# A change to a kernel

A Trainium2 kernel in raw Bass. Each change is traced through the code before it is run; then its result is given, and at the end why.

## The inputs

From the reference program:

~~~python
kernel_name = 'mk_prb_d1_jaxref_r4_515a58'
~~~

The reference program's inputs, by name, type and shape:

~~~text
L0_attn_hidden_states: float32 [1, 2048, 512]
L0_attn_w_qkv: float32 [1536, 512]
L0_attn_w_o: float32 [512, 512]
L0_ffn_gate_W_packed: int32 [4096, 256]
L0_ffn_gate_scales: float32 [4096, 16]
L0_ffn_up_W_packed: int32 [4096, 256]
L0_ffn_up_scales: float32 [4096, 16]
L0_ffn_down_W_packed: int32 [512, 2048]
L0_ffn_down_scales: float32 [512, 128]
~~~

## The kernel

This version passes the check below. Parts that the changes do not touch are left out, as marked.

~~~python
import numpy as np
import concourse.bass as bass
from concourse import mybir
from contextlib import ExitStack
F32 = mybir.dt.float32
F32R = mybir.dt.float32r
BF16 = mybir.dt.bfloat16
F16 = mybir.dt.float16
I32 = mybir.dt.int32
ALU = mybir.AluOpType
ACT = mybir.ActivationFunctionType
AX = mybir.AxisListType
P = 128
S = 2048
H = 512
NH = 16
D = H // NH
MLP = 4096
KT = H // P
TT = S // P
W = 512
TC = S // W
EPS = 1e-5
MASKED = -float(2 ** 100)
NO_MAX = -3.0e38
# ... lines 26 to 30 left out
def norm_and_project(nc, x, wqkv_t, qk_scratch, v_scratch, xn_lo_scratch, xn_hi, xn_lo):
    LOADS = 4
    PER = TT // LOADS
    UNITS_QK = 2 * KT * TC
    UNITS = UNITS_QK + TT
    SLOTS = 4
    with ExitStack() as ctx:
        def sb(name, shape, dt):
            return ctx.enter_context(nc.sbuf_tensor(name, shape, dt))
        def sem(name):
            return ctx.enter_context(nc.semaphore(name))
# ... lines 42 to 45 left out
        ident = sb("ident1", [P, P], F32)
# ... lines 47 to 72 left out
        stored = [sem(f"stored{i}") for i in range(SLOTS)]
# ... lines 74 to 76 left out
        def _(sp):
# ... lines 78 to 87 left out
            for u in range(UNITS):
                sp.wait_ge(hi_made, u + 1)
                if u < UNITS_QK:
                    sp.wait_ge(lo_made, u + 1)
                    ot, tc = divmod(u, TC)
                    rows = slice((ot % KT) * P, (ot % KT + 1) * P)
# ... lines 94 to 107 left out
        def _(pool):
            nc.gpsimd.memset(ident[:, :], 0.0).then_inc(ident_made, 1)
            pool.wait_ge(ident_made, 1)
            nc.gpsimd.affine_select(out=ident[:, :], in_=ident[:, :], compare_op=ALU.not_equal, fill=1.0,
                                    base=0, pattern=[[-1, P]], channel_multiplier=1).then_inc(ident_made, 1)
        @block.scalar
        def _(act):
            def root(i):
                act.wait_ge(stats_made, (2 * PER + 1) * (i + 1))
                cols = slice(i * PER, (i + 1) * PER)
# ... lines 118 to 131 left out
            for u in range(UNITS):
# ... lines 133 to 138 left out
                else:
# ... lines 140 to 142 left out
                    nc.scalar.activation(out_v[:, tt % 2, :], pj[:, u % SLOTS, :], ACT.Copy).then_inc(hi_made, 1)
        @block.vector
        def _(dve):
            def norm(i):
                n = (2 * PER + 1) * i
                cols = slice(i * PER, (i + 1) * PER)
# ... lines 149 to 151 left out
                for k, tt in enumerate(range(i * PER, (i + 1) * PER)):
# ... lines 153 to 155 left out
                nc.vector.tensor_scalar(var_eps[:, cols], mean_var[:, cols, 1], EPS, None,
                                        ALU.add).then_inc(stats_made, 1)
                dve.wait_ge(std_made, i + 1)
                nc.vector.reciprocal(rstd[:, cols], std[:, cols]).then_inc(rstd_made, 1)
                dve.wait_ge(rstd_made, i + 1)
                for tt in range(i * PER, (i + 1) * PER):
                    nc.vector.tensor_scalar(x_sb[:, tt, :], x_sb[:, tt, :], mean_var[:, tt, 0:1],
                                            rstd[:, tt:tt + 1], ALU.subtract, ALU.mult).then_inc(xn_made, 1)
            norm(0)
            for i in range(LOADS):
                if i + 1 < LOADS:
                    norm(i + 1)
                if i > 0:
                    dve.wait_ge(w_hi_made, i)
                    cols = slice((i - 1) * H, i * H)
                    nc.vector.tensor_tensor(w_lo[:, :, cols], w_sb[:, :, cols], w_hi[:, :, cols].bitcast(F32),
                                            ALU.subtract).then_inc(w_lo_made, 1)
                for tt in range(i * PER, (i + 1) * PER):
                    dve.wait_ge(xn_hi_made, tt + 1)
                    cols = slice(tt * P, (tt + 1) * P)
                    nc.vector.tensor_tensor(xn_lo[:, :, cols],
                                            pt[:, tt % 2, :].rearrange("p (k t) -> p k t", k=KT),
                                            xn_hi[:, :, cols].bitcast(F32), ALU.subtract).then_inc(xn_lo_made, 1)
            for u in range(UNITS_QK):
                dve.wait_ge(hi_made, u + 1)
                nc.vector.tensor_tensor(out_lo[:, u % SLOTS, :], pj[:, u % SLOTS, :],
                                        out_hi[:, u % SLOTS, :].bitcast(F32), ALU.subtract).then_inc(lo_made, 1)
        @block.tensor
        def _(pe):
            pe.wait_ge(ident_made, 2)
            for tt in range(TT):
# ... lines 187 to 189 left out
                for kt in range(KT):
                    par, half = divmod(kt, 2)
                    first = 2 * P * half + par
                    last = nc.tensor.transpose(pt[:, tt % 2, kt * P:(kt + 1) * P],
                                               x_sb[:, tt, first:first + 2 * P - 1:2], ident[:, :])
                last.then_inc(transposed, 1)
            pe.wait_ge(xn_lo_made, TT)
            for u in range(UNITS):
                if u % (KT * TC) == 0:
                    pe.wait_ge(w_lo_made, u // (KT * TC) + 1)
                if u >= SLOTS:
                    if u - SLOTS < UNITS_QK:
                        pe.wait_ge(lo_made, u - SLOTS + 1)
                    else:
                        pe.wait_ge(hi_made, u - SLOTS + 1)
                for kt in range(KT):
                    if u < UNITS_QK:
                        ot, tc = divmod(u, TC)
                        o, t = slice(ot * P, (ot + 1) * P), slice(tc * W, (tc + 1) * W)
                        last = mm3(nc, pj[:, u % SLOTS, :], w_hi[:, kt, o], w_lo[:, kt, o],
                                   xn_hi[:, kt, t], xn_lo[:, kt, t], kt == 0, kt == KT - 1)
                    else:
                        tt = u - UNITS_QK
                        o, t = slice(2 * H, 3 * H), slice(tt * P, (tt + 1) * P)
                        last = mm3(nc, pj[:, u % SLOTS, :], xn_hi[:, kt, t], xn_lo[:, kt, t],
# ... lines 215 to 619 stand in the diff
    CHUNKS = MLP // CN
    PAIR = 2
    ROUND = PAIR * TC
    NB = 8
    REP = P // NB
    GELU_A = 0.044715
    GELU_B = 0.7978845608028654
    CODE_SCALE = float(2 ** 14)
    with ExitStack() as ctx:
        acc = acc[:, :].rearrange("p (k t) -> p k t", k=KT)
        def sb(name, shape, dt):
            return ctx.enter_context(nc.sbuf_tensor(name, shape, dt))
        def sem(name):
            return ctx.enter_context(nc.semaphore(name))
        packed = [sb("packed", [P, 3, W], I32)[:, :, :], wo_sb[:, 0:3, :].bitcast(I32)]
# ... lines 635 to 637 left out
        pair = sb("pair", [P, W], I32)
# ... lines 639 to 659 left out
        loaded = [sem(f"ffn_loaded{i}") for i in range(2)]
# ... lines 661 to 677 left out
        def load_chunk(sp, c, par):
            cols = bass.ds(c * CN, CN)
            for m, pk in enumerate((gate_p, up_p)):
                sp.dma_start(packed[par][:, m, :].rearrange("p (k n) -> p k n", k=2),
                             pk[:, cols].rearrange("(k p) n -> p k n", p=P)).then_inc(loaded[par], 16)
            sp.dma_start(packed[par][:, 2, :], down_p[bass.ds(c * P, P), :]).then_inc(loaded[par], 16)
            for b in range(NB):
                rows = slice(b * REP, (b + 1) * REP)
                sp.dma_start(scales[par][rows, :, :].rearrange("p m (k n) -> p m k n", k=2),
                             gate_up_s[:, :, b, cols].partition_broadcast(REP)).then_inc(loaded[par], 16)
                sp.dma_start(down_scales[par][rows, :], down_s[bass.ds(c * NB + b, 1), :].rearrange("a h -> (a h)")
                             .partition_broadcast(REP)).then_inc(loaded[par], 16)
        LOADED = 16 * (3 + 2 * NB)
        @block.sync
        def _(sp):
            load_chunk(sp, 0, 0)
            for tc in range(TC):
                for half in range(2):
                    if tc >= 2:
                        sp.wait_ge(wo_added, 2 * (tc - 2) + half + 1)
                    rows = slice(half * 2 * P, (half + 1) * 2 * P)
# ... lines 699 to 718 left out
        def steps(eng, body):
# ... lines 720 to 727 left out
        def _(act):
            def hi_weights(c, par, m, first=False):
# ... lines 730 to 732 left out
                nc.scalar.activation(w_hi[par][:, m, :, :], weight[:, :, :], ACT.Copy,
                                     scale=CODE_SCALE).then_inc(weight_hi, 1)
# ... lines 735 to 745 left out
            def body(i, j, final, no_weights):
                if not no_weights:
                    c, par, _ = next_chunk(i, j)
# ... lines 749 to 758 left out
        def _(pool):
# ... lines 760 to 772 left out
        def _(dve):
# ... lines 774 to 892 left out
def layer(nc, x, x_t, wqkv_t, wo_t, gate_p, up_p, gate_up_s, down_p, down_s, out_t):
    qk_scratch = nc.dram_tensor("qk_scratch", (2, 2, H, S), F32).ap()
    v_scratch = nc.dram_tensor("v_scratch", (S, NH, D), F32).ap()
    sum_scratch = nc.dram_tensor("sum_scratch", (NH, S), F32).ap()
    rsum_scratch = nc.dram_tensor("rsum_scratch", (NH, S), F32).ap()
    xn_lo_scratch = nc.dram_tensor("xn_lo_scratch", (P, KT, S), F32).ap()
    with nc.sbuf_tensor("xn_hi", [P, KT, S], F32R) as xn_hi:
        with nc.sbuf_tensor("xn_lo_made", [P, KT, S], F32R) as xn_lo:
            norm_and_project(nc, x, wqkv_t, qk_scratch, v_scratch, xn_lo_scratch, xn_hi, xn_lo)
        with (nc.sbuf_tensor("acc", [P, KT * S], F32) as acc,
# ... lines 903 to 907 left out
def kernel(**inputs):
# ... lines 909 to 930 left out
    for name, v in laid.items():
        v = _np.ascontiguousarray(v)
        arrays[f"in_{name}"] = v
        args.append(nc.dram_tensor(f"in_{name}", v.shape, _mybir.dt.from_np(v.dtype), kind="ExternalInput").ap())
    args.append(nc.dram_tensor("out_t", (H, S), _mybir.dt.float32, kind="ExternalOutput").ap())
# ... lines 936 to 938 left out
~~~

## The check

Each version is built for the chip and then run in the instruction-level simulator with its race detector on. The run must end, and the outputs must be finite and agree with the reference within bounds. A version can fail by a data race, a semaphore race, a deadlock, NaN or inf, wrong values, a read of memory that it has not written, or a refusal by the build. The simulator fills memory that was never written with NaN and refuses most reads of bytes that still belong to an earlier tile. The race detector takes semaphore waits and drains, with what follows from them, as order. Queue order serves between TensorE's matmuls and transposes, except in the row-tile case below; on another engine it does not order a compute instruction's write after an earlier compute instruction's read, whatever the distance. It also counts as data races, when nothing orders them, two engines on one PSUM bank and 32-partition quadrant, reads included; two matmuls from different row tiles of one tiling mode into one bank and quadrant; and two Pool instructions in which different Q7 cores both read or both write the same 16 partitions, the cores being counted from each operand's start partition. A wait on an engine's compute instruction covers its earlier compute instructions. Most reads of SBUF or PSUM bytes last written under another tensor's name are refused, padding included.

## Change 1, to the kernel above

~~~diff
--- before.py
+++ after.py
@@ -215,405 +215,406 @@
                                    w_hi[:, kt, o], w_lo[:, kt, o], kt == 0, kt == KT - 1)
                 last.then_inc(projected, 1)
 def attention(nc, qk_scratch, v_scratch, sum_scratch, rsum_scratch, wo_t, wo_sb, attn_t):
-    GROUP = 4
+    PAIRS = NH // 2
+    PB = 2
     ROWS = 3 * D
-    VW = D + 1
-    CAP = W
-    QK_BUFS = GROUP
-    V_BUFS = 2
+    VW = 2 * D
+    ONE = D + 1
     E_BUFS = 4
     LEAD = 2
-    UNITS = [(i, k, min(CAP, P * (i + 1) - k)) for i in range(TT) for k in range(0, P * (i + 1), CAP)]
+    STEPS = [(qc, kt, max(0, kt * P - qc * W)) for qc in range(TC) for kt in range(4 * qc + 4)]
+    NS = len(STEPS)
+    NSTEP = PAIRS * NS
+    ND = NSTEP // 2
+    CHUNK_END = {s: STEPS[s][0] for s in range(NS) if s + 1 == NS or STEPS[s + 1][0] != STEPS[s][0]}
+    CHUNK_START = [next(s for s in range(NS) if STEPS[s][0] == qc) for qc in range(TC)]
+    DIAG = [kt >= 4 * qc for qc, kt, _ in STEPS]
+    UNITS = [(a, i, b, min(W, P * (i + 1) - b * W))
+             for r in range(TC) for i in range(4 * r, 4 * r + 4) for b in range(r + 1) for a in range(2)]
     NU = len(UNITS)
-    STEPS = [(qc, pair, 0 if pair < 2 * qc + 1 else W // 2) for qc in range(TC) for pair in range(2 * qc + 2)]
-    NS = len(STEPS)
-    ND = NS // 2
-    LAST = [s for s in range(NS) if s + 1 == NS or STEPS[s + 1][0] != STEPS[s][0]]
-    CHAIN = 3 * NS // 4
-    BESIDE = {s: [] for s in range(NS)}
-    for u in range(NU):
-        ahead_, s_ = divmod(CHAIN + u * NS // NU, NS)
-        BESIDE[s_].append((2 - ahead_, u))
-    NORMALISE = {(j, s): [] for j in range(GROUP) for s in range(NS)}
-    for n in range(2 * TC):
-        NORMALISE[GROUP - 2, CHAIN + 1 + n // 2].append((n // TC, n % TC, False))
-    for n in range(2 * TC):
-        NORMALISE[GROUP - 1, n + 8].append((2 + n // TC, n % TC, False))
-    for qc in range(TC - 1):
-        NORMALISE[GROUP - 1, LAST[qc] + 5].append((NH // GROUP - 1, qc, True))
+    UNITS_TO = [sum(1 for a, i, b, w in UNITS if i < 4 * r + 4) for r in range(TC)]
+    NUNIT = PAIRS * NU
+    MASKED_UNITS = [n for n in range(NUNIT) if UNITS[n % NU][2] == UNITS[n % NU][1] // 4]
+    FIRST = UNITS_TO[1]
+    DOUBLES_AHEAD = 12
+    unit_end, done = [], FIRST
+    for d in range(ND):
+        done = min(NUNIT, max(done + 4, min(done + 6, 4 * (d + 1) + 4 * DOUBLES_AHEAD)))
+        unit_end.append(done)
+    def units_of(d):
+        return list(range(unit_end[d - 1] if d else FIRST, unit_end[d]))
+    def doubles_with_batch(p, r):
+        last = p * NU + UNITS_TO[r]
+        return -1 if last <= FIRST else next(d for d in range(ND) if unit_end[d] >= last)
+    BATCHES = {d: [] for d in range(-1, ND)}
+    TURNS = {d: [] for d in range(-1, ND)}
+    for p in range(PAIRS):
+        for r in range(TC):
+            BATCHES[doubles_with_batch(p, r)].append((p, r))
+            for a in range(2):
+                first = p * NS + CHUNK_START[r] - LEAD
+                due = first // 2 - 1 - (1 if r else 0)
+                if r < 2:
+                    due = p * NS // 2 - 4 + r
+                TURNS[max(-1, due)].append((p, r, a))
+    turn_index = {}
+    for d in range(-1, ND):
+        for t in TURNS[d]:
+            turn_index[t] = len(turn_index)
     with ExitStack() as ctx:
         def sb(name, shape, dt):
             return ctx.enter_context(nc.sbuf_tensor(name, shape, dt))
         def sem(name):
             return ctx.enter_context(nc.semaphore(name))
-        q_stack = [sb(f"q_stack{i}", [P, S], F32R) for i in range(QK_BUFS)]
-        k_stack = [sb(f"k_stack{i}", [P, S], F32R) for i in range(QK_BUFS)]
-        v_stack = [sb(f"v_stack{i}", [P, TT, VW], F32) for i in range(V_BUFS)]
+        q_stack = [[sb(f"q_stack{i}{a}", [P, S], F32R) for a in range(2)] for i in range(PB)]
+        k_stack = [[sb(f"k_stack{i}{a}", [P, S], F32R) for a in range(2)] for i in range(PB)]
+        v_stack = [sb(f"v_stack{i}", [P, TT, 2, VW], F32) for i in range(PB)]
         e_sb = sb("e_sb", [P, E_BUFS, 2, W], F32)
-        half_sum = sb("half_sum", [VW, 2, W], F32)
-        denom = sb("denom", [1, 2, W], F32)
+        o_sb = sb("o_sb", [P, 2, W], F32)
         recip = sb("recip", [P, W], F32)
-        COMPACT = 3 * D
-        compact, rcompact = recip[0:COMPACT, 0:W // 2], recip[0:COMPACT, W // 2:]
-        max_part = sb("max_part", [P, TT, TC], F32)
-        row_max = sb("row_max", [P, TT], F32)
-        rest1 = sb("rest1", [P, TT], F32)
-        rest2 = sb("rest2", [P, TT], F32)
-        max_cols = sb("max_cols", [P, TT, P], BF16)
+        rsum_rows = sb("rsum_rows", [P, S], F32)
+        compact = sb("compact", [P, 2 * S // P], F32)
+        rcompact = sb("rcompact", [P, 2 * S // P], F32)
+        max_part = sb("max_part", [P, 2, TT, TC], F32)
+        row_max = sb("row_max", [P, 2, TT], F32)
+        rest1 = sb("rest1", [P, 2, TT], F32)
+        rest2 = sb("rest2", [P, 2, TT], F32)
+        max_cols = sb("max_cols", [P, 2, TT, D], BF16)
         ident = sb("ident_bf", [P, P], BF16)
-        mask_q = sb("mask_q", [P, P], BF16)
-        mask_k = sb("mask_k", [P, 2 * P], BF16)
+        mask_k = sb("mask_k", [P, P], BF16)
+        score_mask = sb("score_mask", [P, W], F32)
+        masked_scores = sb("masked_scores", [P, 2, W], F32)
         p_st = ctx.enter_context(nc.psum_tensor("p_st", [P, 2, 2, W], F32))
         p_s = ctx.enter_context(nc.psum_tensor("p_s", [P, 2, W], F32))
         p_o = ctx.enter_context(nc.psum_tensor("p_o", [P, 2, W], F32))
         consts = sem("consts")
-        minus_one = sem("minus_one")
-        qk_loaded = [sem(f"qk_loaded{i}") for i in range(QK_BUFS)]
-        v_loaded = [sem(f"v_loaded{i}") for i in range(V_BUFS)]
+        filled = sem("filled")
+        o_cleared = sem("o_cleared")
+        qk_loaded = [[sem(f"qk_loaded{i}{a}") for a in range(2)] for i in range(PB)]
+        v_loaded = [sem(f"v_loaded{i}") for i in range(PB)]
         scored = sem("scored")
         maxed = sem("maxed")
-        max_step = sem("max_step")
+        row_maxed = sem("row_maxed")
+        split_step = sem("split_step")
         max_split = sem("max_split")
         max_turned = sem("max_turned")
         max_rows = sem("max_rows")
         st_ready = sem("st_ready")
         exp_done = sem("exp_done")
         pv_done = sem("pv_done")
-        half_copied = sem("half_copied")
-        denom_made = sem("denom_made")
-        o_free = sem("o_free")
-        rows_loaded = [sem(f"rows_loaded{g}") for g in range(NH // GROUP)]
-        last_rows = [sem(f"last_rows{qc}") for qc in range(TC)]
+        o_copied = sem("o_copied")
+        o_stored = [sem(f"o_stored{i}") for i in range(2)]
         sums_loaded = sem("sums_loaded")
         sums_inverted = sem("sums_inverted")
         rsums_out = sem("rsums_out")
+        rows_loaded = sem("rows_loaded")
+        normalised = sem("normalised")
         inverted = sem("inverted")
-        normalised = sem("normalised")
+        divided = sem("divided")
         wo_loaded = sem("wo_loaded")
-        sums_out = [sem(f"sums_out{i}") for i in range(2)]
         block = ctx.enter_context(nc.Block())
-        NC = 6
-        def load_qk(sp, h, par):
-            rows = bass.ds(h * D, D)
-            for strip, part in enumerate((0, 0, 1)):
-                sp.dma_start(q_stack[par][strip * D:(strip + 1) * D, :].bitcast(F32),
-                             qk_scratch[0, part, rows, :]).then_inc(qk_loaded[par], 16)
-            for strip, part in enumerate((0, 1, 0)):
-                sp.dma_start(k_stack[par][strip * D:(strip + 1) * D, :].bitcast(F32),
-                             qk_scratch[1, part, rows, :]).then_inc(qk_loaded[par], 16)
-        sum_rows = [t[:, :].bitcast(F32) for t in (q_stack[0], k_stack[0], q_stack[1], k_stack[1])]
-        def load_row(sp, scratch, h, loaded, cols=slice(0, S)):
-            sp.dma_start(sum_rows[h // GROUP][h % GROUP * D:(h % GROUP + 1) * D, cols],
-                         scratch[h, cols].partition_broadcast(D)).then_inc(loaded, 16)
-        def load_v(sp, h, par):
-            sp.dma_start(v_stack[par][:, :, 0:D],
-                         v_scratch[:, bass.ds(h, 1), :].rearrange("(t p) a d -> p t (a d)", p=P)
-                         ).then_inc(v_loaded[par], 16)
+        NC = 4
+        NF = 2 * 2 * PB + PB
+        def attn_rows(p, a, qc):
+            cols = slice((p // 2) * S + qc * W, (p // 2) * S + (qc + 1) * W)
+            return attn_t[(2 * (p % 2) + a) * D:(2 * (p % 2) + a + 1) * D, cols]
+        def turn_bank(r):
+            return 1 if r == 3 else 0
+        def load_pair(sp, p):
+            for a in range(2):
+                rows = slice((2 * p + a) * D, (2 * p + a + 1) * D)
+                for strip, (q_part, k_part) in enumerate(((0, 0), (0, 1), (1, 0))):
+                    to = slice(strip * D, (strip + 1) * D)
+                    sp.dma_start(q_stack[p % PB][a][to, :].bitcast(F32),
+                                 qk_scratch[0, q_part, rows, :]).then_inc(qk_loaded[p % PB][a], 16)
+                    sp.dma_start(k_stack[p % PB][a][to, :].bitcast(F32),
+                                 qk_scratch[1, k_part, rows, :]).then_inc(qk_loaded[p % PB][a], 16)
+        def load_v(sp, p):
+            for a in range(2):
+                sp.dma_start(v_stack[p % PB][:, :, a, 0:D],
+                             v_scratch[:, 2 * p + a, :].rearrange("(t p) d -> p t d", p=P)
+                             ).then_inc(v_loaded[p % PB], 16)
         @block.sync
         def _(sp):
-            load_qk(sp, 0, 0)
-            load_v(sp, 0, 0)
-            for h in range(1, QK_BUFS - 1):
-                load_qk(sp, h, h)
+            load_pair(sp, 0)
+            load_v(sp, 0)
+            load_pair(sp, 1)
+            load_v(sp, 1)
             sp.dma_start(wo_sb[:, :, :], wo_t.rearrange("(k p) o -> p k o", p=P)).then_inc(wo_loaded, 16)
-            def invert_sums(h, heads):
-                n = 1 if h else 0
-                for sums in sums_out:
-                    sp.wait_ge(sums, 16 * (TC // 2 * (h + heads) + 1))
-                sp.dma_start(compact[:, 0:heads * S // COMPACT],
-                             sum_scratch[h:h + heads, :].rearrange("h (a b) -> (h a) b", b=heads * S // COMPACT)
+            def store_chunk(p, qc):
+                c = p * TC + qc
+                sp.wait_ge(o_copied, c + 1)
+                for a in range(2):
+                    rows = 2 * a * D
+                    sp.dma_start(attn_rows(p, a, qc), o_sb[rows:rows + D, c % 2, :]).then_inc(o_stored[c % 2], 16)
+                    sp.dma_start(sum_scratch[2 * p + a:2 * p + a + 1, qc * W:(qc + 1) * W],
+                                 o_sb[rows + D:rows + ONE, c % 2, :]).then_inc(o_stored[c % 2], 16)
+            def load_sums(p):
+                for stored in o_stored:
+                    sp.wait_ge(stored, 64 * (p + 1) * (TC // 2))
+                if p:
+                    sp.wait_ge(sums_inverted, p)
+                sp.dma_start(compact[:, :], sum_scratch[2 * p:2 * p + 2, :].rearrange("h (a b) -> (h a) b", b=2 * S // P)
                              ).then_inc(sums_loaded, 16)
-                sp.wait_ge(sums_inverted, n + 1)
-                sp.dma_start(rsum_scratch[h:h + heads, :].rearrange("h (a b) -> (h a) b", b=heads * S // COMPACT),
-                             rcompact[:, 0:heads * S // COMPACT]).then_inc(rsums_out, 16)
-                sp.wait_ge(rsums_out, 16 * (n + 1))
-            def rows_for_normalisation(j):
-                if j == 1:
-                    invert_sums(0, 3 * GROUP)
-                    for h in range(2 * GROUP):
-                        load_row(sp, rsum_scratch, h, rows_loaded[h // GROUP])
-                elif j == 2:
-                    for h in range(2 * GROUP, 3 * GROUP):
-                        load_row(sp, rsum_scratch, h, rows_loaded[2])
-                else:
-                    invert_sums(3 * GROUP, GROUP - 1)
-                    for h in range(3 * GROUP, NH - 1):
-                        load_row(sp, rsum_scratch, h, rows_loaded[3])
-            def group(g, last):
-                for j in range(GROUP):
-                    h = g * GROUP + j
-                    sp.wait_ge(pv_done, h * NS + E_BUFS)
-                    if not (last and j + QK_BUFS - 1 >= GROUP):
-                        load_qk(sp, h + QK_BUFS - 1, (j + QK_BUFS - 1) % QK_BUFS)
-                    if not (last and j + 1 >= GROUP):
-                        load_v(sp, h + 1, (j + 1) % V_BUFS)
-                    for qc in range(TC):
-                        sp.wait_ge(denom_made, h * TC + qc + 3)
-                        sp.dma_start(sum_scratch[bass.ds(h, 1), qc * W:(qc + 1) * W],
-                                     denom[:, qc % 2, :]).then_inc(sums_out[qc % 2], 16)
-                        if last and qc == 0 and j > 0:
-                            rows_for_normalisation(j)
-                        if last and j == GROUP - 1:
-                            sp.wait_ge(sums_out[qc % 2], 16 * (h * (TC // 2) + qc // 2 + 2))
-                            load_row(sp, sum_scratch, h, last_rows[qc], slice(qc * W, (qc + 1) * W))
-            sp.sem_inc(sums_out[0], 16)
-            sp.sem_inc(sums_out[1], 16)
-            with sp.Fori(0, NH // GROUP - 1) as g:
-                group(g, False)
-            group(NH // GROUP - 1, True)
+            def load_reciprocals(p):
+                sp.wait_ge(sums_inverted, p + 1)
+                sp.dma_start(rsum_scratch[2 * p:2 * p + 2, :].rearrange("h (a b) -> (h a) b", b=2 * S // P),
+                             rcompact[:, :]).then_inc(rsums_out, 16)
+                sp.wait_ge(rsums_out, 16 * (p + 1))
+                if p >= 2:
+                    sp.wait_ge(normalised, TC * (p - 1))
+                for a in range(2):
+                    rows = (2 * (p % 2) + a) * D
+                    sp.dma_start(rsum_rows[rows:rows + D, :],
+                                 rsum_scratch[2 * p + a, :].partition_broadcast(D)).then_inc(rows_loaded, 16)
+            for p in range(PAIRS):
+                if 0 < p < PAIRS - 1:
+                    sp.wait_ge(st_ready, p * NS)
+                    load_pair(sp, p + 1)
+                    sp.wait_ge(pv_done, p * NS)
+                    load_v(sp, p + 1)
+                if p > 0:
+                    store_chunk(p - 1, TC - 1)
+                    load_sums(p - 1)
+                    load_reciprocals(p - 1)
+                if p < PAIRS - 1:
+                    for qc in range(TC - 1):
+                        store_chunk(p, qc)
             sp.wait_ge(wo_loaded, 16)
-        def ahead(g, j, s, steps, last):
-            dj, s = divmod(s + steps, NS)
-            if last and j + dj >= GROUP:
-                return None
-            return g * GROUP + j + dj, (j + dj) % GROUP, s
         @block.gpsimd
         def _(pool):
             nc.gpsimd.memset(ident[:, :], 0.0).then_inc(consts, 1)
-            nc.gpsimd.memset(mask_q[:, :], 0.0).then_inc(consts, 1)
-            nc.gpsimd.memset(mask_k[:, 0:P], MASKED).then_inc(consts, 1)
-            nc.gpsimd.memset(mask_k[:, P:], 0.0).then_inc(consts, 1)
-            nc.gpsimd.memset(max_cols[:, :, :], 0.0).then_inc(consts, 1)
-            nc.gpsimd.memset(max_part[:, :, :], NO_MAX).then_inc(consts, 1)
+            nc.gpsimd.memset(score_mask[:, :], 0.0).then_inc(consts, 1)
+            nc.gpsimd.memset(mask_k[:, :], 0.0).then_inc(consts, 1)
+            nc.gpsimd.memset(max_cols[:, :, :, :], 0.0).then_inc(consts, 1)
             pool.wait_ge(consts, NC)
             nc.gpsimd.affine_select(out=ident[:, :], in_=ident[:, :], compare_op=ALU.not_equal, fill=1.0,
                                     base=0, pattern=[[-1, P]], channel_multiplier=1).then_inc(consts, 1)
-            nc.gpsimd.affine_select(out=mask_q[:, :], in_=mask_q[:, :], compare_op=ALU.is_ge, fill=MASKED,
-                                    base=0, pattern=[[-1, P]], channel_multiplier=1).then_inc(consts, 1)
-            nc.gpsimd.affine_select(out=mask_k[:, P:], in_=mask_k[:, P:], compare_op=ALU.is_ge, fill=MASKED,
+            nc.gpsimd.affine_select(out=score_mask[:, W - P:], in_=score_mask[:, W - P:], compare_op=ALU.is_ge,
+                                    fill=MASKED, base=0, pattern=[[-1, P]], channel_multiplier=1).then_inc(consts, 1)
+            nc.gpsimd.affine_select(out=mask_k[:, :], in_=mask_k[:, :], compare_op=ALU.is_ge, fill=MASKED,
                                     base=0, pattern=[[1, P]], channel_multiplier=-1).then_inc(consts, 1)
             pool.wait_ge(consts, NC + 3)
-            for n, k in enumerate(k_stack):
-                nc.gpsimd.memset(k[ROWS:P, :].bitcast(F32), 0.0).then_inc(minus_one, 1)
-                pool.wait_ge(minus_one, 2 * n + 1)
-                nc.gpsimd.memset(k[ROWS:ROWS + 3, :].bitcast(F32), -1.0).then_inc(minus_one, 1)
-                pool.wait_ge(minus_one, 2 * n + 2)
-            for v in v_stack:
-                nc.gpsimd.memset(v[:, :, D:VW], 1.0).then_inc(minus_one, 1)
+            n = 0
+            for i in range(PB):
+                for k in k_stack[i]:
+                    nc.gpsimd.memset(k[ROWS:P, :].bitcast(F32), 0.0).then_inc(filled, 1)
+                    pool.wait_ge(filled, n + 1)
+                    nc.gpsimd.memset(k[ROWS:ROWS + 3, :].bitcast(F32), -1.0).then_inc(filled, 1)
+                    pool.wait_ge(filled, n + 2)
+                    n += 2
+                nc.gpsimd.memset(v_stack[i][:, :, :, D:VW], 1.0).then_inc(filled, 1)
+                n += 1
+                pool.wait_ge(filled, n)
+            def split(p, r):
+                n = p * TC + r
+                tiles = slice(4 * r, 4 * r + 4)
+                pool.wait_ge(row_maxed, n + 1)
+                if p:
+                    pool.wait_ge(max_turned, turn_index[p - 1, r, 1] + 1)
+                nc.gpsimd.tensor_copy(max_cols[:, :, tiles, 0], row_max[:, :, tiles]).then_inc(split_step, 1)
+                pool.wait_ge(split_step, 4 * n + 1)
+                nc.gpsimd.tensor_tensor(rest1[:, :, tiles], row_max[:, :, tiles], max_cols[:, :, tiles, 0],
+                                        ALU.subtract).then_inc(split_step, 1)
+                pool.wait_ge(split_step, 4 * n + 2)
+                nc.gpsimd.tensor_copy(max_cols[:, :, tiles, 1], rest1[:, :, tiles]).then_inc(split_step, 1)
+                pool.wait_ge(split_step, 4 * n + 3)
+                nc.gpsimd.tensor_tensor(rest2[:, :, tiles], rest1[:, :, tiles], max_cols[:, :, tiles, 1],
+                                        ALU.subtract).then_inc(split_step, 1)
+                pool.wait_ge(split_step, 4 * n + 4)
+                nc.gpsimd.tensor_copy(max_cols[:, :, tiles, 2], rest2[:, :, tiles]).then_inc(max_split, 1)
+            def normalise(p, qc):
+                rows = slice(2 * (p % 2) * D, (2 * (p % 2) + 2) * D)
+                here = attn_t[rows, (p // 2) * S + qc * W:(p // 2) * S + (qc + 1) * W]
+                pool.wait_ge(rows_loaded, 32 * (p + 1))
+                nc.gpsimd.tensor_tensor(here, here, rsum_rows[rows, qc * W:(qc + 1) * W],
+                                        ALU.mult).then_inc(normalised, 1)
+            for p, r in BATCHES[-1]:
+                split(p, r)
+            for d in range(ND):
+                for p, r in BATCHES[d]:
+                    split(p, r)
+                p, s = divmod(2 * d, NS)
+                if p and s in (14, 16, 26, 28):
+                    normalise(p - 1, {14: 0, 16: 1, 26: 2, 28: 3}[s])
         @block.scalar
         def _(act):
-            def max_row(h, par, r):
-                act.wait_ge(max_turned, h * TC + r + 1)
-                nc.scalar.activation(q_stack[par][ROWS:P, r * W:(r + 1) * W], p_o[ROWS:P, 0, :],
+            def max_row(p, r, a):
+                act.wait_ge(max_turned, turn_index[p, r, a] + 1)
+                nc.scalar.activation(q_stack[p % PB][a][ROWS:P, r * W:(r + 1) * W], p_o[ROWS:P, turn_bank(r), :],
                                      ACT.Copy).then_inc(max_rows, 1)
-            def exps(h, s):
-                qc, pair, q0 = STEPS[s]
-                w = W - q0
-                act.wait_ge(st_ready, h * NS + s + 1)
-                act.wait_ge(pv_done, h * NS + s + 1)
-                nc.scalar.activation(e_sb[:, s % E_BUFS, :, 0:w], p_st[:, s % 2, :, 0:w], ACT.Exp,
+            def exps(g):
+                w = W - STEPS[g % NS][2]
+                act.wait_ge(st_ready, g + 1)
+                if g >= E_BUFS:
+                    act.wait_ge(pv_done, g - E_BUFS + 1)
+                nc.scalar.activation(e_sb[:, g % E_BUFS, :, 0:w], p_st[:, g % 2, :, 0:w], ACT.Exp,
                                      scale=SCALE).then_inc(exp_done, 1)
-            def copy_half(h, s):
-                qc = STEPS[s][0]
-                act.wait_ge(pv_done, h * NS + s + 1 + E_BUFS)
-                nc.scalar.activation(half_sum[:, qc % 2, :], p_o[0:VW, qc % 2, :],
-                                     ACT.Copy).then_inc(half_copied, 1)
-            act.sem_inc(exp_done, 2)
-            for r in range(TC):
-                max_row(0, 0, r)
-            for s in range(LEAD):
-                exps(0, s)
-            def group(g, last):
-                for j in range(GROUP):
-                    h = g * GROUP + j
-                    final = last and j == GROUP - 1
-                    for d in range(ND):
-                        for s in (2 * d, 2 * d + 1):
-                            if (at := ahead(g, j, s, LEAD, last)) is not None:
-                                exps(at[0], at[2])
-                        if d >= ND - 2 and not final:
-                            for r in (2 * (d - ND + 2), 2 * (d - ND + 2) + 1):
-                                max_row(h + 1, (j + 1) % QK_BUFS, r)
-                        if 2 * d + 1 in LAST:
-                            copy_half(h, 2 * d + 1)
-            with act.Fori(0, NH // GROUP - 1) as g:
-                group(g, False)
-            group(NH // GROUP - 1, True)
+            def copy_out(p, qc):
+                c = p * TC + qc
+                act.wait_ge(pv_done, p * NS + CHUNK_START[qc] + 4 * (qc + 1))
+                if c >= 2:
+                    act.wait_ge(o_stored[c % 2], 64 * (c // 2))
+                nc.scalar.activation(o_sb[0:VW + ONE, c % 2, :], p_o[0:VW + ONE, qc % 2, :],
+                                     ACT.Copy).then_inc(o_copied, 1)
+            for t in TURNS[-1]:
+                max_row(*t)
+            for g in range(LEAD):
+                exps(g)
+            for d in range(ND):
+                p, s = divmod(2 * d - 1, NS)
+                if d and s in CHUNK_END:
+                    if p < PAIRS - 1:
+                        copy_out(p, CHUNK_END[s])
+                for g in (2 * d + LEAD, 2 * d + LEAD + 1):
+                    if g < NSTEP:
+                        exps(g)
+                for t in TURNS[d]:
+                    max_row(*t)
         @block.vector
         def _(dve):
-            dve.wait_ge(consts, NC)
-            dve.sem_inc(o_free, 2)
-            dve.sem_inc(denom_made, 2)
-            def unit_max(h, u):
-                i, k, w = UNITS[u]
-                dve.wait_ge(scored, h * NU + u + 1)
-                nc.vector.reduce_max(max_part[:, i, k // CAP:k // CAP + 1],
-                                     p_s[:, u % 2, 0:w], AX.X).then_inc(maxed, 1)
-            def split_max(h, first=False):
-                dve.wait_ge(maxed, (h + 1) * NU + 2)
-                if not first:
-                    dve.wait_ge(max_turned, h * TC)
-                nc.vector.reduce_max(row_max[:, :], max_part[:, :, :], AX.X).then_inc(max_step, 1)
-                dve.wait_ge(max_step, h * 5 + 1)
-                nc.vector.tensor_copy(max_cols[:, :, ROWS], row_max[:, :]).then_inc(max_step, 1)
-                dve.wait_ge(max_step, h * 5 + 2)
-                nc.vector.tensor_tensor(rest1[:, :], row_max[:, :], max_cols[:, :, ROWS],
-                                        ALU.subtract).then_inc(max_step, 1)
-                dve.wait_ge(max_step, h * 5 + 3)
-                nc.vector.tensor_copy(max_cols[:, :, ROWS + 1], rest1[:, :]).then_inc(max_step, 1)
-                dve.wait_ge(max_step, h * 5 + 4)
-                nc.vector.tensor_tensor(rest2[:, :], rest1[:, :], max_cols[:, :, ROWS + 1],
-                                        ALU.subtract).then_inc(max_step, 1)
-                dve.wait_ge(max_step, h * 5 + 5)
-                nc.vector.tensor_copy(max_cols[:, :, ROWS + 2], rest2[:, :]).then_inc(max_split, 1)
-            def add_halves(g, h, j, qc):
-                dve.wait_ge(half_copied, h * TC + qc + 1)
-                nc.vector.tensor_tensor(attn_t[j * D:(j + 1) * D, bass.ds(g * S + qc * W, W)],
-                                        p_o[2 * D:3 * D, qc % 2, :], half_sum[0:D, qc % 2, :],
-                                        ALU.add).then_inc(o_free, 1)
-                dve.wait_ge(sums_out[qc % 2], (h * 2 + qc // 2 + 1) * 16)
-                nc.vector.tensor_tensor(denom[:, qc % 2, :], p_o[3 * D:3 * D + 1, qc % 2, :],
-                                        half_sum[D:VW, qc % 2, :], ALU.add).then_inc(denom_made, 1)
-            for u in range(NU):
-                unit_max(0, u)
-            split_max(0, first=True)
-            for s in range(CHAIN, NS):
-                for heads, u in BESIDE[s]:
-                    unit_max(heads - 1, u)
-            def invert_compact(n, heads):
-                dve.wait_ge(sums_loaded, 16 * (n + 1))
-                if n:
-                    dve.wait_ge(rsums_out, 16 * n)
-                cols = slice(0, heads * S // COMPACT)
-                nc.vector.reciprocal(rcompact[:, cols], compact[:, cols]).then_inc(sums_inverted, 1)
-            def normalise(g, qc, last_head):
-                cols = slice(qc * W, (qc + 1) * W)
-                heads = slice(0, P) if g < NH // GROUP - 1 else slice(P - D, P) if last_head else slice(0, P - D)
-                factor = sum_rows[g][heads, cols]
-                if last_head:
-                    dve.wait_ge(last_rows[qc], 16)
-                    if qc:
-                        dve.wait_ge(normalised, qc)
-                    nc.vector.reciprocal(recip[heads, :], factor).then_inc(inverted, 1)
-                    factor = recip[heads, :]
-                    dve.wait_ge(inverted, qc + 1)
-                    dve.wait_ge(o_free, (NH - 1) * TC + qc + 3)
+            nc.vector.memset(p_o[:, :, :], 0.0).then_inc(o_cleared, 1)
+            dve.wait_ge(consts, NC + 3)
+            def unit_max(n):
+                a, i, b, w = UNITS[n % NU]
+                part = max_part[:, a, i, b:b + 1]
+                dve.wait_ge(scored, n + 1)
+                if b == i // 4:
+                    m = MASKED_UNITS.index(n)
+                    if m >= 2:
+                        dve.wait_ge(maxed, MASKED_UNITS[m - 2] + 1)
+                    nc.vector.tensor_tensor_reduce(out=masked_scores[:, m % 2, 0:w], in0=p_s[:, n % 2, 0:w],
+                                                   in1=score_mask[:, W - w:], scale=1.0, scalar=NO_MAX, op0=ALU.add,
+                                                   op1=ALU.max, accum_out=part).then_inc(maxed, 1)
                 else:
-                    dve.wait_ge(rows_loaded[g], 16 * min(GROUP, NH - 1 - g * GROUP))
-                chunk = attn_t[heads, g * S + qc * W:g * S + (qc + 1) * W]
-                last = nc.vector.tensor_tensor(chunk, chunk, factor, ALU.mult)
-                if last_head:
-                    last.then_inc(normalised, 1)
-            def group(g, last):
-                for j in range(GROUP):
-                    h = g * GROUP + j
-                    for s in range(NS):
-                        if last and (j, s) in ((1, 6), (GROUP - 1, 6)):
-                            invert_compact(j // 2, 3 * GROUP if j == 1 else GROUP - 1)
-                        if last:
-                            for piece in NORMALISE[j, s]:
-                                normalise(*piece)
-                        if s == CHAIN and not (last and j + 1 >= GROUP):
-                            split_max(h + 1)
-                        for heads, u in BESIDE[s]:
-                            if not (last and j + heads >= GROUP):
-                                unit_max(h + heads, u)
-                        if s - 2 in LAST:
-                            add_halves(g, h, j, STEPS[s - 2][0])
-                    add_halves(g, h, j, TC - 1)
-                if last:
-                    normalise(g, TC - 1, True)
-            with dve.Fori(0, NH // GROUP - 1) as g:
-                group(g, False)
-            group(NH // GROUP - 1, True)
+                    nc.vector.reduce_max(part, p_s[:, n % 2, 0:w], AX.X).then_inc(maxed, 1)
+            def join_parts(p, r):
+                tiles = slice(4 * r, 4 * r + 4)
+                dve.wait_ge(maxed, p * NU + UNITS_TO[r])
+                if p:
+                    dve.wait_ge(max_split, (p - 1) * TC + r + 1)
+                nc.vector.reduce_max(row_max[:, :, tiles], max_part[:, :, tiles, 0:r + 1], AX.X).then_inc(row_maxed, 1)
+            def invert_sums(p):
+                dve.wait_ge(sums_loaded, 16 * (p + 1))
+                if p:
+                    dve.wait_ge(rsums_out, 16 * p)
+                nc.vector.reciprocal(rcompact[:, :], compact[:, :]).then_inc(sums_inverted, 1)
+            def divide(qc):
+                p = PAIRS - 1
+                dve.wait_ge(pv_done, p * NS + CHUNK_START[qc] + 4 * (qc + 1))
+                if qc:
+                    dve.wait_ge(divided, 2 * qc)
+                nc.vector.reciprocal(recip[:, :], p_o[:, qc % 2, :]).then_inc(inverted, 1)
+                dve.wait_ge(inverted, qc + 1)
+                for a in range(2):
+                    rows = 2 * a * D
+                    nc.vector.tensor_tensor(attn_rows(p, a, qc), p_o[rows:rows + D, qc % 2, :],
+                                            recip[rows + D:rows + VW, :], ALU.mult).then_inc(divided, 1)
+            for n in range(FIRST):
+                unit_max(n)
+                for p, r in BATCHES[-1]:
+                    if n + 1 == UNITS_TO[r]:
+                        join_parts(p, r)
+            for d in range(ND):
+                p, s = divmod(2 * d - 1, NS)
+                if p == PAIRS - 1 and s in CHUNK_END:
+                    divide(CHUNK_END[s])
+                if p and s == 7:
+                    invert_sums(p - 1)
+                for n in units_of(d):
+                    unit_max(n)
+                for p, r in BATCHES[d]:
+                    join_parts(p, r)
+            divide(TC - 1)
         @block.tensor
         def _(pe):
-            pe.sem_inc(pv_done, E_BUFS)
+            def scores(n):
+                p, u = divmod(n, NU)
+                a, i, b, w = UNITS[u]
+                if u < 2:
+                    pe.wait_ge(qk_loaded[p % PB][a], 96 * (p // PB + 1))
+                if n >= 2:
+                    pe.wait_ge(maxed, n - 1)
+                nc.tensor.matmul(p_s[:, n % 2, 0:w], q_stack[p % PB][a][0:ROWS, i * P:(i + 1) * P],
+                                 k_stack[p % PB][a][0:ROWS, b * W:b * W + w], start=True, stop=True
+                                 ).then_inc(scored, 1)
+            def turn_max(p, r, a):
+                pe.wait_ge(max_split, p * TC + r + 1)
+                if r < 2:
+                    if p:
+                        pe.wait_ge(o_copied, (p - 1) * TC + 3)
+                elif p < PAIRS - 1:
+                    pe.wait_ge(o_copied, p * TC + r - 1)
+                else:
+                    pe.wait_ge(divided, 2 * (r - 1))
+                if turn_index[p, r, a]:
+                    pe.wait_ge(max_rows, turn_index[p, r, a])
+                for t in range(W // P):
+                    last = nc.tensor.matmul(p_o[ROWS:P, turn_bank(r), t * P:(t + 1) * P],
+                                            max_cols[:, a, 4 * r + t, :], ident[:, :], start=True, stop=True)
+                last.then_inc(max_turned, 1)
+            def scores_t(g):
+                p, s = divmod(g, NS)
+                qc, kt, q0 = STEPS[s]
+                if kt == 0:
+                    pe.wait_ge(max_rows, turn_index[p, qc, 1] + 1)
+                if g >= 2:
+                    pe.wait_ge(exp_done, g - 1)
+                for a in range(2):
+                    last = nc.tensor.matmul(p_st[:, g % 2, a, 0:W - q0], k_stack[p % PB][a][:, kt * P:(kt + 1) * P],
+                                            q_stack[p % PB][a][:, qc * W + q0:(qc + 1) * W], start=True,
+                                        stop=not DIAG[s])
+                if DIAG[s]:
+                    for a in range(2):
+                        last = nc.tensor.matmul(p_st[:, g % 2, a, 0:P], ident[:, :], mask_k[:, :], start=False,
+                                                stop=True)
+                last.then_inc(st_ready, 1)
+            def product_v(g):
+                p, s = divmod(g, NS)
+                qc, kt, q0 = STEPS[s]
+                c = p * TC + qc
+                if s == 0:
+                    pe.wait_ge(v_loaded[p % PB], 32 * (p // PB + 1))
+                if kt == 0:
+                    pe.wait_ge(max_rows, max(i for t, i in turn_index.items() if t[0] == p and t[1] <= max(1, qc)) + 1)
+                    if c >= 2:
+                        if p < PAIRS - 1 or qc < 2:
+                            pe.wait_ge(o_copied, c - 1)
+                        else:
+                            pe.wait_ge(divided, 2 * (qc - 1))
+                pe.wait_ge(exp_done, g + 1)
+                width = ONE if p < PAIRS - 1 else VW
+                for a in range(2):
+                    last = nc.tensor.matmul(p_o[a * VW:a * VW + width, qc % 2, q0:], v_stack[p % PB][:, kt, a, 0:width],
+                                            e_sb[:, g % E_BUFS, a, 0:W - q0], start=kt == 0, stop=s in CHUNK_END)
+                last.then_inc(pv_done, 1)
             pe.wait_ge(consts, NC + 3)
-            def scores(h, par, u):
-                i, k, w = UNITS[u]
-                diagonal = k + w == P * (i + 1)
-                pe.wait_ge(maxed, h * NU + u + 1)
-                last = nc.tensor.matmul(p_s[:, u % 2, 0:w], q_stack[par][0:ROWS, i * P:(i + 1) * P],
-                                        k_stack[par][0:ROWS, k:k + w], start=True, stop=not diagonal)
-                if diagonal:
-                    last = nc.tensor.matmul(p_s[:, u % 2, w - P:w], ident[:, :], mask_q[:, :],
-                                            start=False, stop=True)
-                last.then_inc(scored, 1)
-            def turn_max(h, r):
-                if r == 0:
-                    pe.wait_ge(max_split, h + 1)
-                    pe.wait_ge(o_free, h * TC + 1)
-                    pe.wait_ge(denom_made, h * TC + 1)
-                pe.wait_ge(max_rows, h * TC + r + 1)
-                for t in range(W // P):
-                    last = nc.tensor.matmul(p_o[:, 0, t * P:(t + 1) * P], max_cols[:, r * (W // P) + t, :],
-                                            ident[:, :], start=True, stop=True)
-                last.then_inc(max_turned, 1)
-            def scores_t(h, par, s):
-                qc, pair, q0 = STEPS[s]
-                w = W - q0
-                if pair == 0:
-                    pe.wait_ge(max_rows, h * TC + qc + 2)
-                pe.wait_ge(exp_done, h * NS + s + 1)
-                for t in range(2):
-                    kt = 2 * pair + t
-                    diagonal = kt * P >= qc * W
-                    last = nc.tensor.matmul(p_st[:, s % 2, t, 0:w], k_stack[par][:, kt * P:(kt + 1) * P],
-                                            q_stack[par][:, qc * W + q0:(qc + 1) * W], start=True,
-                                            stop=not diagonal)
-                    if diagonal:
-                        last = nc.tensor.matmul(p_st[:, s % 2, t, 0:(t + 1) * P], ident[:, :],
-                                                mask_k[:, (1 - t) * P:], start=False, stop=True)
-                last.then_inc(st_ready, 1)
-            def product_v(h, par, s):
-                qc, pair, q0 = STEPS[s]
-                w = W - q0
-                if pair == 0:
-                    pe.wait_ge(o_free, h * TC + qc + 1)
-                    pe.wait_ge(denom_made, h * TC + qc + 1)
-                if s == 0:
-                    pe.wait_ge(max_rows, (h + 1) * TC + 1)
-                pe.wait_ge(exp_done, h * NS + s + 3)
-                for t in range(2):
-                    last = nc.tensor.matmul(p_o[2 * t * D:2 * t * D + VW, qc % 2, q0:], v_stack[par][:, 2 * pair + t, :],
-                                            e_sb[:, s % E_BUFS, t, 0:w], start=pair == 0, stop=s in LAST)
-                last.then_inc(pv_done, 1)
-            pe.sem_inc(maxed, 2)
-            pe.sem_inc(max_rows, 1)
-            for u in range(NU):
-                if u == 0:
-                    pe.wait_ge(qk_loaded[0], 96)
-                scores(0, 0, u)
-            for r in range(TC):
-                turn_max(0, r)
-            pe.wait_ge(minus_one, 2 * QK_BUFS + V_BUFS)
-            for s in range(LEAD):
-                scores_t(0, 0, s)
-            for s in range(CHAIN, NS):
-                for heads, u in BESIDE[s]:
-                    if u == 0:
-                        pe.wait_ge(qk_loaded[heads - 1], 96)
-                    scores(heads - 1, heads - 1, u)
-            def scores_beside(g, j, s, last):
-                for heads, u in BESIDE[s]:
-                    if last and j + heads >= GROUP:
-                        continue
-                    par = (j + heads) % QK_BUFS
-                    if u == 0:
-                        pe.wait_ge(qk_loaded[par], (g + (j + heads) // QK_BUFS + 1) * 96)
-                    scores(g * GROUP + j + heads, par, u)
-            def group(g, last):
-                for j in range(GROUP):
-                    h = g * GROUP + j
-                    turns = not (last and j + 1 >= GROUP)
-                    pe.wait_ge(v_loaded[j % V_BUFS], (g * (GROUP // V_BUFS) + j // V_BUFS + 1) * 16)
-                    for d in range(ND):
-                        s = 2 * d
-                        scores_beside(g, j, s, last)
-                        for n in (s, s + 1):
-                            if (at := ahead(g, j, n, LEAD, last)) is not None:
-                                scores_t(*at)
-                        if turns and d >= ND - 2:
-                            turn_max(h + 1, 2 * (d - ND + 2))
-                        scores_beside(g, j, s + 1, last)
-                        product_v(h, j % V_BUFS, s)
-                        product_v(h, j % V_BUFS, s + 1)
-                        if turns and d >= ND - 2:
-                            turn_max(h + 1, 1 + 2 * (d - ND + 2))
-            with pe.Fori(0, NH // GROUP - 1) as g:
-                group(g, False)
-            group(NH // GROUP - 1, True)
+            for n in range(FIRST):
+                scores(n)
+            pe.wait_ge(o_cleared, 1)
+            for t in TURNS[-1]:
+                turn_max(*t)
+            pe.wait_ge(filled, NF)
+            for g in range(LEAD):
+                scores_t(g)
+            for d in range(ND):
+                units = units_of(d)
+                spread = [units[i * len(units) // 4:(i + 1) * len(units) // 4] for i in range(4)]
+                for i in range(2):
+                    for n in spread[i]:
+                        scores(n)
+                    if 2 * d + LEAD + i < NSTEP:
+                        scores_t(2 * d + LEAD + i)
+                for n in spread[2]:
+                    scores(n)
+                for t in TURNS[d][0::2]:
+                    turn_max(*t)
+                for g in (2 * d, 2 * d + 1):
+                    product_v(g)
+                for t in TURNS[d][1::2]:
+                    turn_max(*t)
+                for n in spread[3]:
+                    scores(n)
 def project_and_feed_forward(nc, x_t, xn_lo_scratch, gate_p, up_p, gate_up_s, down_p, down_s, xn_hi, xn_lo, wo_sb,
                              acc, out_t):
     CN = 2 * P
~~~

### Trace

1. Diff hunks in order, all inside `attention`.
- Constants: heads go in pairs, `VW = 2 * D` = 64, `ONE` = 33; new tables `STEPS`, `UNITS`, `unit_end`, `BATCHES`, `TURNS`, `turn_index`.
- SBUF: `q_stack`/`k_stack` per pair and head, `v_stack` with two heads, new `o_sb`, `rsum_rows`, `score_mask`, `masked_scores`; PSUM `p_st` 4 banks, `p_s` 2, `p_o` 2.
- Semaphores: `filled`, `o_cleared`, `row_maxed`, `split_step`, `o_copied`, `o_stored`, `divided`; the preset increments are gone.
- Sync: loads, `store_chunk`, `load_sums`, `load_reciprocals`, unrolled.
- Pool: masks, fills, `split`, `normalise`.
- Scalar: `max_row`, `exps`, `copy_out`. Vector: `p_o` memset, `unit_max`, `join_parts`, `invert_sums`, `divide`.
- Tensor: `scores`, `turn_max`, `scores_t`, `product_v` and the loop over `d` with `spread`.

2. Space. q and k stacks take 32 KiB each, v 16, e 16, `rsum_rows` 8, `o_sb` 4, `masked_scores` 4, `recip`, `score_mask` and `max_cols` 2 each, small ones about 1.5: near 120 KiB. With `xn_hi` 32, an attention buffer of 32 and `wo_sb` 8 that is about 192 KiB, below the roughly 208 KiB that the Trainium skill's SBUF page leaves usable. PSUM is exactly eight banks.

3. Tables by hand. P=128, W=512, TC=4, TT=16, PAIRS=8. `STEPS` has 4+8+12+16 = 40 entries, so `NS`=40, `ND`=160, `CHUNK_START` = [0, 4, 12, 24]. `UNITS` has 8, 16, 24, 32 entries for r = 0..3, so `UNITS_TO` = [8, 24, 48, 80], `NU`=80, `NUNIT`=640, `FIRST`=24.

4. Score operands. q strips are parts 0,0,1 and k strips 0,1,0, giving hi·hi, hi·lo, lo·hi. Rows 96..98 of k are -1 and 99..127 are 0, with waits on `filled` between the two overlapping memsets. `turn_max` writes 32 partitions from 96, whose first three are the max pieces. The subtraction in `scores_t` is sound.

5. Masks. `mask_k` keeps q-k>=0, placed at the first 128 columns of a diagonal step, where `q0 = kt*P - qc*W`. `score_mask[:, W - w:]` keeps q-k>=0 in its last 128 columns, matching w = 128*(i%4+1). Both orientations are right.

6. Does `unit_max` overwrite PSUM or scratch unordered? `scores(n)` waits `maxed >= n-1`, so unit n-2 has been read from bank n%2. `masked_scores` slot m%2 is covered by `dve.wait_ge(maxed, MASKED_UNITS[m - 2] + 1)`. For `max_part`, the next pair's writes come some 80 units later, and `scored` carries PE's wait on unit n-2, which covers the earlier `join_parts`. No race appears here.

7. The quadrant shared in `p_o`: head 1's sums sit at partition 96, where turns write also. Turn r=2 goes to bank 0 and waits `o_copied` >= 4p+1 (chunk 0 out); r=3 goes to bank 1 and waits 4p+2 (chunk 1 out); r<2 waits for chunk 2 of the previous pair. `product_v` waits `max_rows` before opening a chunk. Bank use is ordered by those waits.

8. Schedule of units. `done` starts at 24. d=0: max(28, min(30, 52)) = 30. d=1: 36. d=2: 42. d=3: max(46, min(48, 64)) = 48. So `units_of(3)` = 42..47. `doubles_with_batch(0, 2)` looks for `unit_end[d] >= 48`, which is d=3: `BATCHES[3]` holds (0, 2).

9. Schedule of turns. For p=0, r=2: `first` = 0+12-2 = 10, `due` = 5-1-1 = 3; the `if r < 2` override does not apply. `TURNS[3]` = [(0,2,0), (0,2,1)]. Batch and turn fall in the same double. Is the batch's input issued on PE before the turn?

10. PE at d=3. With six units, the bounds i*6//4 are 0,1,3,4,6: `spread` = [42], [43,44], [45], [46,47]. The order is scores 42, `scores_t(8)`, scores 43,44, `scores_t(9)`, scores 45, then `for t in TURNS[d][0::2]: turn_max(*t)`, then the two products, turn (0,2,1), and only then `for n in spread[3]: scores(n)` with 46 and 47.

11. What `turn_max(0,2,0)` waits for: `pe.wait_ge(max_split, p * TC + r + 1)` = 3. Only Pool's `split` increments `max_split`, once per call. `BATCHES[-1]` gives (0,0) and (0,1), value 2; the third is `split(0, 2)` at d=3. It waits `row_maxed` >= 3, which `join_parts(0, 2)` gives. DVE runs `join_parts` after `unit_max(46)` and `unit_max(47)`, and it also waits `maxed` >= 48. `unit_max(46)` waits `scored` >= 47, which comes from `scores(46)`, queued on PE behind the turn.

12. Can anything break the cycle? `scored` is incremented only by `scores`, in n order, and stands at 46 when PE stops. The PE reorder window pulls only LDWEIGHTS ahead, and matmuls stay in program order by the Trainium skill's TensorE page; the wait itself blocks the queue. The circle PE → Pool → DVE → PE holds on every schedule.

13. Another instance. For (0,3), `unit_end[9]` = 84 is the first at or above 80, so its batch is at d=9; the turn is due at 22//2-2 = 9. Unit 79 is in `spread[1]`, but DVE must finish unit 83 before joining, and 82,83 are in `spread[3]`. It would stop too. For p=1, r=2 the batch is d=19 and the turn d=23; steady state has slack, so the fault lies in the first pair.

14. Does PE reach d=3? The initial turns have `max_split` 1 and 2 from `BATCHES[-1]`, with `scores` 0..23 first. `exps` 0..9 need products up to 5, all issued by d=2. `copy_out(0,0)` at ACT's d=2 needs `pv_done` 4, issued at d=1. So PE arrives there.

15. Other early risks: `tensor_tensor_reduce` takes one PSUM and one SBUF input, legal under the one-PSUM-input rule; the builder's signature is not shown. The `p_o` memset precedes turns by `o_cleared`, and `copy_out` of partitions 33..63 reads its zeros. Pool's fills are separated by `filled`.

16. Weighing: the wait in `turn_max(0, 2, 0)` at d=3 cannot be met, with certainty and in the first pair; no earlier race, unwritten read or refusal was found. The forecast is a deadlock.

Verdict before the run: it deadlocks (chance of passing: 4 in 100).

### Result

The version deadlocked.

~~~text
DeadlockException: Deadlock detected!
simulate(): machine quiescent with 17 timeline(s) still parked — deadlock:
  core 0 I-1388: parked on SemWait { wait: SyncWait { sync_type: semaphore, id: 146, ant_name: Some("o_copied"), wait_mode: sem_ge_imm, wait_value: Some(2), wait_reg: None }, receive_overhead_ns: 0 }
  core 0 I-1744: parked on SemWait { wait: SyncWait { sync_type: semaphore, id: 138, ant_name: Some("row_maxed"), wait_mode: sem_ge_imm, wait_value: Some(3), wait_reg: None }, receive_overhead_ns: 35 }
  core 0 I-2166: parked on SemWait { wait: SyncWait { sync_type: semaphore, id: 141, ant_name: Some("max_turned"), wait_mode: sem_ge_imm, wait_value: Some(5), wait_reg: None }, receive_overhead_ns: 8 }
[cut]
~~~

## Trying a fix

Step 11 found this fault. The printed lines fit it: `row_maxed` 3 is Pool in `split(0, 2)`, `max_turned` 5 is ScalarE in `max_row(0, 2, 0)`, `o_copied` 2 is the store of chunk 1. The list is cut. A repair must finish each batch one double before its turn.

~~~diff
--- before.py
+++ after.py
@@ -240,5 +240,5 @@
     unit_end, done = [], FIRST
     for d in range(ND):
-        done = min(NUNIT, max(done + 4, min(done + 6, 4 * (d + 1) + 4 * DOUBLES_AHEAD)))
+        done = min(NUNIT, max(done + 4, min(done + 8, 4 * (d + 1) + 4 * DOUBLES_AHEAD)))
         unit_end.append(done)
     def units_of(d):
~~~

`unit_end` becomes 32, 40, 48, 56, 64, 72, 76, 80, so batches (0, 2) and (0, 3) end at d=2 and d=7, before turns at d=3 and d=9. The steady rate, later due dates and buffers stay as they were. The risk is a second fault: `normalise` of odd pairs starts at partition 64 while `split` starts at 0, so different Q7 cores may touch the same partitions unordered. The deadlock should go; that hazard keeps the chance moderate. Chance of passing: 57 in 100.

The patched version failed with a data race.

~~~text
RaceCondition: Serialization hazard (Pool instruction with Q7 core 4 reading SBUF partitions 64-79 then Pool instruction with Q7 core 0 reading SBUF partitions 64-79): the earlier instruction is Pool instruction #89 and engine Pool is only synchronized with Pool instructions through #88 when the current instruction issues; two Q7 cores both reading, or both writing, the same 16 SBUF partitions at the same time can corrupt data and hang the Pool engine (seen on trn2 hardware). Make the Pool engine wait for the earlier instruction's completion before it issues the current one.
Earlier instruction:
I-1858 :  PL TensorCopy wait:S[split_step]>=48 out=[dt.bfloat16@max_cols_set+386:[[1024, 128], [512, 2], [32, 4]]] in=[dt.float32@rest2_set+12:[[32, 128], [16, 2], [1, 4]]]  update:S[max_split]++1
Current instruction:
[cut]
~~~

### A second try, on top of the first

The first fault is gone: the message reports no deadlock, but a Pool hazard that it hid. The earlier instruction, #89, waits `split_step` 48 = 4·11+4, so it is the last `tensor_copy` of `split(2, 3)`, reading `rest2` from partition 0; core 4 reads partitions 64-79. The current instruction is cut; by the code it is `normalise(1, 0)`, also at d=47, whose `rows` start at 64, so core 0 reads the same partitions. Pool is known complete only through #88. The reverse pair is open too: `normalise(1, 1)` at d=48, then `split(3, 0)` at d=49. Change 1 set this off by adding both functions without a completion wait at their ends. A repair needs both waits; placed inside the functions they cover every call.

~~~diff
--- before.py
+++ after.py
@@ -424,4 +424,5 @@
                 pool.wait_ge(split_step, 4 * n + 4)
                 nc.gpsimd.tensor_copy(max_cols[:, :, tiles, 2], rest2[:, :, tiles]).then_inc(max_split, 1)
+                pool.wait_ge(max_split, n + 1)
             def normalise(p, qc):
                 rows = slice(2 * (p % 2) * D, (2 * (p % 2) + 2) * D)
@@ -430,4 +431,5 @@
                 nc.gpsimd.tensor_tensor(here, here, rsum_rows[rows, qc * W:(qc + 1) * W],
                                         ALU.mult).then_inc(normalised, 1)
+                pool.wait_ge(normalised, p * TC + qc + 1)
             for p, r in BATCHES[-1]:
                 split(p, r)
~~~

Splits run in order n = 0..31 and normalisations in order p·4+qc, so the counts n+1 and p·TC+qc+1 are exactly those reached. Pool alone raises both semaphores and waits for work already issued, so no new circle arises. Every change of start partition between 0 and 64 is then separated. The run had reached pair 2, so numerics of the early path built and ran; an unordered access later, or in the last pair's `divide`, remains possible. Chance of passing: 77 in 100.

The patched version passed the check.

The run confirms the cure of the deadlock and the Pool hazard together; it was not run on a chip. It proves neither Pool wait alone. "A repair must finish each batch one double before its turn" is false: the same double serves if all its scores are queued first. The Pool waits order more than needed: for even pairs `normalise` starts at 0, like `split`, and that overlap is given up.

## Why change 1 failed

The rule: a wait on an in-order queue must not stand ahead of an instruction that its own increment depends on. Here `units_of` and `due` are planned separately, while the TensorE loop puts `spread[3]` behind the turns. Before the change, a head's units ended before step `CHAIN` = 15, where `split_max` ran, and `turn_max` followed from step 16.

The second rule: Pool queue order does not hold one Q7 core behind another, and the cores are counted from the operand's start partition. Two Pool instructions in which different cores both read or both write the same 16 partitions need a completion wait or an explicit drain between them. Before the change, in `attention`, the maxima were split and the rows normalised on VectorE, and Pool only made constants and fills.

A chip would hang too at the first fault: the wait stands ahead of the needed matmuls, and the TensorE page keeps MATMULs in program order, pulling only LDWEIGHTS ahead.

The trace in hindsight. The forecast was right. Steps 8 to 12 decided it, and their numbers recount correctly; I-1744's `row_maxed` value of 3 confirms step 11.

Step 7 is false for the last pair: "r=2 goes to bank 0 and waits `o_copied` >= 4p+1". At p=7 the code waits for `divided` >= 2 instead, and 4 for r=3.

Step 2's buffer size for `wo_sb` rested on a left-out line; the build going through settles space.

The trace never followed Pool's `split` against `normalise`, so step 16's "no earlier race, unwritten read or refusal was found" rested on an incomplete search. The race lies after the deadlock and showed once that was gone. The patched version orders the two with waits on `max_split` and `normalised`.

To carry over. When a schedule table places a consumer and its producer's inputs in the same loop trip, expand that trip's issue order on the in-order engine and check that every instruction the consumer's wait depends on is queued before it, the first pair included. When work moves to Pool, also compare the start partitions of any two instructions with no completion wait between them.
